# A change to a kernel

A Trainium2 kernel in Tile for eight cores. Each change is traced through the code before it is run; then its result is given, and at the end why.

## The inputs

From the reference program:

~~~python
kernel_name = 'mk_audio_tower_d1_tok_aud1d512_r4_cd9c0c'
~~~

The reference program's inputs, by name, type and shape, before any split over the cores:

~~~text
x: bfloat16 [4, 20000]
L0_tok_W: bfloat16 [48, 128]
L0_tok_b: bfloat16 [128]
L0_tok_effective_scale: bfloat16 [1]
L0_attn_q_real: bfloat16 [128]
L0_attn_q_imag: bfloat16 [128]
L0_attn_k_real: bfloat16 [128]
L0_attn_k_imag: bfloat16 [128]
L0_attn_v_real: bfloat16 [128]
L0_attn_v_imag: bfloat16 [128]
L0_ffn_W_router: bfloat16 [128, 8]
L0_ffn_W1: bfloat16 [8, 128, 512]
L0_ffn_b1: bfloat16 [8, 512]
L0_ffn_W2: bfloat16 [8, 512, 128]
L0_ffn_b2: bfloat16 [8, 128]
~~~

## The kernel

This version passes the check below.

~~~python
import re
import numpy as np
import ml_dtypes
import concourse.bass as bass
from concourse import mybir
F32 = mybir.dt.float32
BF16 = mybir.dt.bfloat16
ALU = mybir.AluOpType
ACT = mybir.ActivationFunctionType
AX = mybir.AxisListType
P = 104
HALF = 416
NK = 832
D = 128
E = 8
EPS = 1e-5
ORDER = """
S00 W1 hc0 S01 mx00 qc V1 mx01 V0 hc2 S10 vc0 mc0 S11 NT0 mx10 S20 vc2 nc0a mx11 hc3 T00 vc1 mx20 T01 ex00 S30
mc1 ex01 NT1 mx30 hc1 S21 PV0 nc1a mx21 T11 T10 rec0 mc2 ac0 ex11 W1 NT2 ex10 W1 bs0 S31 nc2a x2_0v ag0 PV1
ln0 mx31 sd0 T21 rs0 rec1 T20 mc3 ac1 XP0 ex21 NT3 W1 xc0v ex20 bs1 W1 lg0 F00 nc3a x2_1v ag1 PV2 ln1 ra0 rb0
rl00a T31 rc0 F01 sd1 rd0 rec2 XP1 F02 ex31 ac2 rl01a T30 re0 bs2 G00 x2_2v ex30 ag2 F03 xc1v rf0 cb0 rg0
rl02a G01 st00 lg1 rs1 PV3 ln2 ra1 rl03a F10 rb1 G02 st01 rs2 rc1 sd2 F07 rl10a rec3 XP2 G03 ac3 rd1 xc2v ctp0
rl07a bs3 F11 ctc0 lg2 st02 F12 rl11a ag3 re1 G10 st03 rl12a F04 ra2 G11 x2_3v rf1 ln3 rb2 cb1 sd3 F05 rg1 rs3
rc2 st10 bp0 XP3 rl04a ctp1 ba0 xc3a G12 ctc1 st11 lg3 rl05a F13 G04 st12 rd2 re2 F20 rl13a G05 st04 F06 rf2
rl20a ra3 G13 cb2 st05 rl06a F14 rb3 rg2 G20 st13 rl14a rc3 F21 G06 st20 rd3 re3 F15 rl21a st06 G07 rl15a F22
rf3 st07 cb3 G14 rl22a F30 rg3 st14 G21 ctp3 rl30a bp1 st21 G15 ba1 ctp2 ctc3 F31 ctc2 G30 st15 F23 rl31a st30
bp3 G22 rl23a F24 ba3 G31 st22 F16 rl24a G23 st31 rl16a F32 G24 st23 F33 rl32a st24 G16 F17 rl33a G32 st16
rl17a F34 G33 st32 F35 rl34a st33 G17 rl35a F25 st17 G34 rl25a F36 G35 st34 rl36a F37 st35 G25 rl37a F26 st25
G36 rl26a bp2 F27 st36 G37 rl27a ba2 G26 st37 W1 st26 G27 W1 st27
"""
def input_shard_spec():
    return {"x": (("core_a", "core_b"), None)}
def _consts():
    n = np.arange(128)
    th = 2 * np.pi * (np.outer(n, n) % 128) / 128
    c = np.cos(th) / np.sqrt(128)
    s = np.sin(th) / np.sqrt(128)
    return np.concatenate([c, s, -c], axis=1).astype(ml_dtypes.bfloat16)
I32 = mybir.dt.int32
def bc(ap, n):
    return bass.AP(ap.tensor, ap.offset, [*ap.ap, [0, n]])
def bc_mid(ap, n):
    a = list(ap.ap)
    return bass.AP(ap.tensor, ap.offset, [a[0], [0, n], *a[1:]])
def kernel(tc, ins, outs):
    nc = tc.nc
    v, sc, te, gp = nc.vector, nc.scalar, nc.tensor, nc.gpsimd
    with (
        tc.sbuf_pool(name="w", bufs=1) as w,
        tc.sbuf_pool(name="work", bufs=4) as wk,
        tc.psum_pool(name="ph", bufs=2) as ph,
        tc.psum_pool(name="py", bufs=2) as py,
        tc.psum_pool(name="pa", bufs=4) as pa,
        tc.manual_schedule(),
    ):
        body(tc, nc, v, sc, te, gp, ins, outs[0], w, wk, ph, py, pa)
def body(tc, nc, v, sc, te, gp, ins, out, w, wk, ph, py, pa):
    x = ins["x"]
    fil_src = {nm: ins["L0_attn_" + nm][:].unsqueeze(1) for nm in
               ["q_real", "k_real", "v_real", "q_imag", "k_imag", "v_imag"]}
    sc.preload_act_table_set("exp_and_others")
    wa = w.tile([128, D], BF16, name="wa")
    v.memset(wa[:], 0.0)
    sc.dma_start(out=wa[48:49, :], in_=ins["L0_tok_b"][:].unsqueeze(0))
    ident = w.tile([128, 128], BF16, name="ident")
    gp.memset(ident[:], 0.0)
    gp.affine_select(out=ident[:], in_=ident[:], compare_op=ALU.not_equal, fill=1.0, base=0,
                     pattern=[[-1, 128]], channel_multiplier=1)
    xr = w.tile([P, 2, 120], BF16, name="xr")
    x_ap = x[:, :]
    nc.sync.dma_start(out=xr[:], in_=bass.AP(x_ap.tensor, x_ap.offset, [[96, P], [9984, 2], [1, 120]]))
    nc.sync.dma_start(out=wa[0:48, :], in_=ins["L0_tok_W"][:, :])
    es = w.tile([P, 1], BF16, name="es")
    gp.dma_start(out=es[:], in_=bass.AP(ins["L0_tok_effective_scale"][:].tensor, 0, [[0, P], [1, 1]]))
    cst = w.tile([128, 384], BF16, name="cst")
    cdr = nc.inline_tensor(_consts(), name="consts_k")
    sc.dma_start(out=cst[:], in_=cdr[:, :])
    cm, sm, ncm = cst[:, 0:128], cst[:, 128:256], cst[:, 256:384]
    filb = w.tile([128, 6], BF16, name="filb")
    for i, nm in enumerate(["q_real", "k_real", "v_real", "q_imag", "k_imag", "v_imag"]):
        eng = (nc.sync, nc.sync, gp, sc, sc, gp)[i]
        eng.dma_start(out=filb[:, i : i + 1], in_=fil_src[nm])
    NPE = 4
    iden7 = w.tile([128, 128], BF16, name="iden7")
    gp.affine_select(out=iden7[:], in_=ident[:], compare_op=ALU.not_equal, fill=-1.0, base=-127,
                     pattern=[[0, 128]], channel_multiplier=1)
    w1r = w.tile([128, NPE, 512], BF16, name="w1r")
    w1 = w.tile([128, E, 512], BF16, name="w1")
    w1l = w.tile([127, E - NPE, 512], BF16, name="w1l")
    w2 = w.tile([128, E, 4, D], BF16, name="w2")
    w1_ap = ins["L0_ffn_W1"][:, :, :]
    for g in range(2):
        es_ = slice(2 * g, 2 * g + 2)
        nc.sync.dma_start(out=w1r[:, es_, :], in_=w1_ap[es_].rearrange("e c h -> c e h"))
    for g in range(2, 4):
        es_ = slice(2 * g, 2 * g + 2)
        nc.sync.dma_start(out=w1[0:127, es_, :], in_=w1_ap[es_, 0:127].rearrange("e c h -> c e h"))
        nc.sync.dma_start(
            out=w1l[:, 2 * g - NPE : 2 * g + 2 - NPE, :],
            in_=bass.AP(w1_ap.tensor, 2 * g * 65536 + 127 * 512, [[0, 127], [65536, 2], [1, 512]]),
        )
    nc.sync.dma_start(out=w1[127:128, :, :], in_=ins["L0_ffn_b1"][:, :].unsqueeze(0))
    for g in range(4):
        es_ = slice(2 * g, 2 * g + 2)
        nc.sync.dma_start(
            out=w2[:, es_], in_=ins["L0_ffn_W2"][:, :, :][es_].rearrange("e (k p) c -> p e k c", p=128)
        )
    wr = w.tile([128, E], BF16, name="wr")
    gp.dma_start(out=wr[:], in_=ins["L0_ffn_W_router"][:, :])
    wrl = w.tile([128, E], BF16, name="wrl")
    wr_ap = ins["L0_ffn_W_router"][:, :]
    gp.dma_start(out=wrl[:], in_=bass.AP(wr_ap.tensor, 127 * E, [[0, 128], [1, E]]))
    b2 = w.tile([128, D], BF16, name="b2")
    gp.memset(b2[:], 0.0)
    gp.dma_start(out=b2[0:E, :], in_=ins["L0_ffn_b2"][:, :])
    fz = w.tile([128, 512], BF16, name="fz")
    v.memset(fz[:], 0.0)
    segT = w.tile([128, NK], BF16, name="segT")
    v.memset(segT[:], 1.0)
    pidv = v.partition_id() % 2
    segS = w.tile([128, 896], BF16, name="segS")
    v.memset(segS[:], 0.0)
    bmat = w.tile([128, 49], BF16, name="bmat")
    v.memset(bmat[:], 0.0)
    wv = w.tile([128, D], BF16, name="wv")
    v.memset(wv[:], 0.0)
    vv = w.tile([128, 7, 132], BF16, name="vv")
    v.memset(vv[:, 0:6, 128:129], 1.0)
    v.memset(vv[:, 6, :], 0.0)
    v.memset(vv[0:64, 6, 128:129], 1.0)
    qt = w.tile([128, HALF], BF16, name="qt")
    x2 = w.tile([P, 4, D], BF16, name="x2")
    zt = w.tile([P, 4, 128], BF16, name="zt")
    cbt = w.tile([P, 4, 128], BF16, name="cbt")
    tie = w.tile([P, E], F32, name="tie")
    epst = w.tile([P, 1], F32, name="epst")
    wt = [None]
    def warm(n, cols=512):
        if wt[0] is None:
            wt[0] = pa.tile([128, 512], F32, name="warm", tag="t")
        for _ in range(n):
            te.matmul(wt[0][:, 0:cols], fz[:, 0:128], fz[:, 0:cols], start=True, stop=True)
    def filler(n):
        f = ph.tile([128, 512], F32, name="fillt", tag="t")
        for _ in range(n):
            te.matmul(f[:], fz[:, 0:128], fz[:], start=True, stop=True)
    warm(4)
    tt = w.tile([P, 6], F32, name="tt")
    sc.activation(tt[:, 0:1], es[:], ACT.Tanh)
    wsum = w.tile([49, 2], F32, name="wsum")
    wmu = w.tile([128, 2], BF16, name="wmu")
    v.memset(wmu[:], 0.0)
    wc = w.tile([49, D], BF16, name="wc")
    for h in range(2):
        ps = ph.tile([48, HALF], BF16, name="pseg", tag="t")
        for j in range(4):
            te.transpose(ps[:, j * P : (j + 1) * P], xr[:, h, 24 * j : 24 * j + 48], ident[0:P, 0:P])
        if h == 0:
            v.tensor_copy(segT[0:48, 0:HALF], ps[:])
        else:
            sc.copy(segT[0:48, HALF:NK], ps[:])
    warm(1, 304)
    v.tensor_reduce(wsum[:, 0:1], wa[0:49, :], AX.X, ALU.add)
    v.tensor_scalar(wsum[:, 1:2], wsum[:, 0:1], 1.0 / D, None, ALU.mult)
    v.tensor_scalar(wc[:], wa[0:49, :], wsum[:, 1:2], None, ALU.subtract)
    v.tensor_tensor(tt[:, 1:2], tt[:, 0:1], tt[:, 0:1], ALU.mult)
    v.tensor_scalar(tt[:, 3:4], tt[:, 0:1], 0.0, 2.0, ALU.is_ge, ALU.mult)
    v.tensor_scalar(tt[:, 1:2], tt[:, 1:2], 1e-30, None, ALU.max)
    v.tensor_scalar(tt[:, 3:4], tt[:, 3:4], 1.0, None, ALU.subtract)
    v.reciprocal(tt[:, 2:3], tt[:, 1:2])
    zp = [p_.tile([P, 2, D], F32, name=f"zp{i}", tag="t") for i, p_ in enumerate((ph, pa, pa, ph))]
    mp = pa.tile([P, 8, 2], F32, name="mp", tag="t")
    st = w.tile([P, 14, 8], F32, name="st")
    SS, U2, MEAN, VAR, EU, Y, A, S_, H, UN, TH, MM, R, RU = (st[:, i, :] for i in range(14))
    gm = w.tile([P, 3, 8], F32, name="gm")
    gown = w.tile([P, 3, 4], F32, name="gown")
    junk = w.tile([P, 6, D], BF16, name="junk")
    pw = py.tile([128, 49], BF16, name="pwt", tag="t")
    def zmm(o, i):
        te.matmul(o, segT[:, i * P : (i + 1) * P], wa[:], start=True, stop=True)
    for i in (0, 1, 2, 3, 6, 7, 4, 5):
        zmm(zp[i // 2][:, i % 2, :], i)
        if i == 7:
            te.transpose(pw[:], wc[:], ident[0:49, 0:49])
    bn = w.tile([P, 2, 6], F32, name="bn")
    bq = w.tile([P, 2, 2], F32, name="bq")
    for k in range(6):
        sc.activation(junk[:, k, :], zp[k // 2][:, k % 2, :], ACT.Square,
                      accum_out=SS[:, k : k + 1])
    for k in range(2):
        v.bn_stats(bn[:, k, :], zp[3][:, k, :])
    wct = w.tile([128, 49], BF16, name="wct")
    v.tensor_copy(wct[:], pw[:])
    bm = bn[:, :, 1:6:3]
    v.scalar_tensor_tensor(bq[:], bm, 64.0, bm, ALU.mult, ALU.mult)
    v.tensor_copy(wmu[0:49, 0:1], wsum[:, 1:2])
    v.tensor_tensor(bq[:], bq[:], bn[:, :, 2:6:3], ALU.add)
    v.tensor_tensor(wmu[0:49, 1:2], wsum[:, 1:2], wmu[0:49, 0:1], ALU.subtract)
    v.tensor_reduce(SS[:, 6:8], bq[:], AX.X, ALU.add)
    warm(1)
    pcs = py.tile([128, 3, 49], F32, name="pcsw", tag="t")
    te.matmul(pcs[:, 0, :], cm, wct[:], start=True, stop=True)
    te.matmul(pcs[:, 1, :], sm, wct[:], start=True, stop=True)
    te.matmul(pcs[:, 2, :], ncm, wct[:], start=True, stop=True)
    for i in range(8):
        te.matmul(mp[:, i, :], segT[:, i * P : (i + 1) * P], wmu[:], start=True, stop=True)
    t3 = w.tile([128, 3, 49], F32, name="t3")
    sc.copy(t3[:], pcs[:])
    gp.memset(zt[:], 0.0)
    gp.memset(cbt[:], 0.0)
    for e in range(E):
        gp.memset(tie[:, e : e + 1], e * 1e-6)
    gp.memset(epst[:], EPS)
    y = w.tile([128, 2, 3, 49], BF16, name="yfil")
    yt = w.tile([128, 2, 3, 98], F32, name="yt")
    for fs in (slice(0, 2), slice(2, 3)):
        n = fs.stop - fs.start
        for i, t in enumerate((t3[:, 0:2, :], t3[:, 1:3, :])):
            gp.tensor_tensor(yt[:, i, fs], bc_mid(t.rearrange("p a b -> p (a b)"), n),
                             bc(filb[:, 3 * i + fs.start : 3 * i + fs.stop], 98), ALU.mult)
        gp.tensor_tensor(
            y[:, :, fs].rearrange("p a f n -> p f a n"), yt[:, 0, fs].rearrange("p f (a n) -> p f a n", a=2),
            yt[:, 1, fs].rearrange("p f (a n) -> p f a n", a=2), ALU.add)
    gp.memset(segS[64:65, :], 1.0)
    wrp = w.tile([128, E], BF16, name="wrp")
    gp.tensor_tensor(wrp[:], wr[:], wrl[:], ALU.subtract)
    for e in range(NPE, E):
        gp.tensor_tensor(w1[0:127, e, :], w1[0:127, e, :], w1l[:, e - NPE, :], ALU.subtract)
    def w1pe(e):
        pc = ph.tile([127, 512], F32, name="pw1", tag="t")
        te.matmul(pc[:], iden7[:, 0:127], w1r[:, e, :], start=True, stop=True)
        sc.copy(w1[0:127, e, :], pc[:])
    w1pe(0)
    w1pe(1)
    warm(1)
    pidt = te.partition_id() % 2
    warm(1)
    v.tensor_scalar(U2, SS, tt[:, 1:2], 1e-30, ALU.mult, ALU.max)
    v.tensor_scalar(Y.bitcast(I32), U2.bitcast(I32), -0.5, 1597463007.0, ALU.mult, ALU.add)
    v.tensor_scalar(tt[:, 2:3], tt[:, 2:3], EPS, None, ALU.mult)
    v.tensor_tensor(A, Y, U2, ALU.mult)
    v.tensor_reduce(MEAN, mp[:], AX.X, ALU.add)
    v.tensor_tensor(tt[:, 4:5], tt[:, 0:1], tt[:, 3:4], ALU.mult)
    v.tensor_tensor(S_, A, Y, ALU.mult)
    v.tensor_tensor(VAR, MEAN, MEAN, ALU.mult)
    v.tensor_scalar(H, S_, 0.375, -1.25, ALU.mult, ALU.add)
    v.scalar_tensor_tensor(VAR, SS, 1.0 / D, VAR, ALU.mult, ALU.subtract)
    v.tensor_tensor(H, H, S_, ALU.mult)
    v.tensor_scalar(EU, U2, tt[:, 2:3], None, ALU.mult)
    v.scalar_tensor_tensor(UN, H, 1.875, A, ALU.add, ALU.mult)
    sc.activation(TH, UN, ACT.Tanh)
    sc.preload_act_table_set("natural_log_exp_and_others")
    v.memset(qt[:], 0.0)
    v.scalar_tensor_tensor(RU, H, 1.875, Y, ALU.add, ALU.mult)
    ps = py.tile([128, 2, 49], F32, name="ppq", tag="t")
    te.matmul(ps[:], cm, y[:, 0, 0:2, :], start=True, stop=False)
    te.matmul(ps[:], sm, y[:, 1, 0:2, :], start=False, stop=True)
    pqk = w.tile([128, 2, 49], BF16, name="pqk")
    w1pe(2)
    w1pe(3)
    Y2, A2, S2, H2, VM, YM = (w.tile([P, 8], F32, name=f"ch{i}")[:] for i in range(6))
    v.scalar_tensor_tensor(VM, TH, 0.996, VAR, ALU.min, ALU.mult)
    v.tensor_scalar(MM, TH, 0.996, tt[:, 3:4], ALU.min, ALU.mult)
    v.scalar_tensor_tensor(VM, TH, 0.996, VM, ALU.min, ALU.mult)
    G = gm[:, 0, :]
    v.scalar_tensor_tensor(G, RU, tt[:, 4:5], MM, ALU.mult, ALU.mult)
    v.tensor_tensor(VM, VM, EU, ALU.add)
    v.tensor_copy(pqk[:], ps[:])
    warm(1)
    pbm = py.tile([49, 49], F32, name="pb", tag="t")
    te.matmul(pbm[:], pqk[:, 0, :], pqk[:, 1, :], start=True, stop=True)
    v.tensor_tensor(gm[:, 1, :], G, MEAN, ALU.mult)
    v.tensor_scalar(Y2.bitcast(I32), VM.bitcast(I32), -0.5, 1597463007.0, ALU.mult, ALU.add)
    v.tensor_scalar(gm[:, 2, :], gm[:, 1, :], -1.0, None, ALU.mult)
    v.tensor_tensor(A2, Y2, VM, ALU.mult)
    v.tensor_tensor(YM, Y2, MM, ALU.mult)
    v.tensor_tensor(S2, A2, Y2, ALU.mult)
    v.tensor_scalar(bmat[0:49, :], pbm[:], float(1.0 / np.sqrt(128.0)), None, ALU.mult)
    v.tensor_copy(gown[:], gm[:].rearrange("p a (h j) -> p a h j", h=2)[:, :, bass.ds(pidv, 1), :]
                  .rearrange("p a o j -> p a (o j)"))
    v.tensor_scalar(H2, S2, 0.375, -1.25, ALU.mult, ALU.add)
    v.tensor_tensor(H2, H2, S2, ALU.mult)
    v.scalar_tensor_tensor(R, H2, 1.875, YM, ALU.add, ALU.mult)
    warm(1)
    pq = py.tile([P, 4, 49], F32, name="pq", tag="t")
    for j in range(4):
        te.matmul(pq[:, j, :], segT[:, bass.ds(pidt * HALF + j * P, P)], bmat[:], start=True, stop=True)
    pwv = py.tile([49, D], F32, name="pwv", tag="t")
    te.matmul(pwv[:], y[:, 0, 2, :], cm, start=True, stop=False)
    te.matmul(pwv[:], y[:, 1, 2, :], sm, start=False, stop=True)
    zown = ph.tile([P, 4, D], F32, name="zown", tag="t")
    for j in range(4):
        te.matmul(zown[:, j, :], segT[:, bass.ds(pidt * HALF + j * P, P)], wa[:], start=True, stop=True)
    warm(1)
    hres = w.tile([P, 4, D], F32, name="hres")
    def t_hc(j):
        sc.activation(hres[:, j, :], zown[:, j, :], ACT.Identity, bias=gown[:, 2, j : j + 1],
                      scale=gown[:, 0, j : j + 1])
    ws = w.tile([P, 2, 4, 49], BF16, name="ws")
    qs = w.tile([P, 4, 49], BF16, name="qs")
    xb = xr[:]
    r4 = R.rearrange("p (h j) -> p h j", h=2)
    sc.copy(ws[:, :, :, 48], r4)
    sc.copy(wv[0:49, :], pwv[:])
    rown = r4[:, bass.ds(pidv, 1), :].rearrange("p o j -> p (o j)")
    for h in range(2):
        xwin = bass.AP(xb.tensor, xb.offset + 120 * h, [xb.ap[0], [24, 4], [1, 48]])
        v.tensor_tensor(ws[:, h, :, 0:48], xwin, bc(r4[:, h, :], 48), ALU.mult)
        if h == 0:
            v.tensor_tensor(qs[:], pq[:], bc(rown, 49), ALU.mult)
    pqt = None
    for h in range(2):
        ps = pa.tile([49, HALF], BF16, name="pseg2", tag="t")
        for j in range(4):
            te.transpose(ps[:, j * P : (j + 1) * P], ws[:, h, j, :], ident[0:P, 0:P])
        if h == 0:
            v.tensor_copy(segS[0:49, 0:HALF], ps[:])
            v.tensor_copy(segS[0:49, NK:896], ps[:, 0:64])
            pqt = pa.tile([49, HALF], BF16, name="pqt", tag="t")
            for j in range(4):
                te.transpose(pqt[:, j * P : (j + 1) * P], qs[:, j, :], ident[0:P, 0:P])
            sc.copy(qt[0:49, 0:P], pqt[:, 0:P])
        else:
            sc.copy(segS[0:49, HALF:NK], ps[:])
    x2T = w.tile([128, 4, P], BF16, name="x2T")
    acc = w.tile([P, 4, D], F32, name="acc")
    CC = w.tile([P, 4, E], F32, name="cc")
    ct = w.tile([128, 4, P], BF16, name="ct")
    rt = w.tile([P, 4, 4, E], F32, name="rt")
    sm_ = w.tile([P, 4, 16], F32, name="small")
    pt, sb = {}, {}
    def t_qc():
        sc.copy(qt[0:49, P:HALF], pqt[:, P:HALF])
    def t_V(g):
        vp = pt["V", g] = py.tile([128, 4, D], F32, name="vp", tag="t")
        for i in range(4 if g == 0 else 3):
            c = 4 * g + i
            te.matmul(vp[:, i, :], segS[:, c * 128 : (c + 1) * 128], wv[:], start=True, stop=True)
    def t_vc(k):
        if k == 0:
            sc.copy(vv[:, 0:4, 0:D], pt["V", 0][:])
        elif k == 1:
            sc.copy(vv[:, 4:6, 0:D], pt["V", 1][:, 0:2, :])
        else:
            sc.copy(vv[0:64, 6, 0:D], pt["V", 1][0:64, 2, :])
    nmx = w.tile([P, 4, 2], F32, name="nmx")
    def t_S(j, h):
        s = pt["S", j, h] = pa.tile([P, HALF], F32, name="s", tag="t")
        te.matmul(s[:], qt[:, j * P : (j + 1) * P], segS[:, h * HALF : (h + 1) * HALF], start=True, stop=True)
    def t_mx(j, h):
        v.tensor_reduce(nmx[:, j, h : h + 1], pt["S", j, h][:], AX.X, ALU.max, negate=True)
    def t_mc(j):
        v.tensor_tensor(zt[:, j, 64:65], nmx[:, j, 0:1], nmx[:, j, 1:2], ALU.min)
    def t_NT(j):
        nt = pt["NT", j] = pa.tile([128, P], F32, name="nt", tag="t")
        te.matmul(nt[:], zt[:, j, :], ident[0:P, 0:P], start=True, stop=True)
    def copy(eng, o, i):
        if eng == "ACT":
            sc.copy(o, i)
        else:
            v.tensor_copy(o, i)
    def t_nc(j, eng="ACT"):
        copy(eng, qt[64:65, j * P : (j + 1) * P], pt["NT", j][64:65, :])
    def t_T(j, b):
        sT = pt["T", j, b] = pa.tile([128, 4, 128], F32, name="sT", tag="t")
        for i in range(4 - b):
            c = 4 * b + i
            te.matmul(sT[:, i, 0:P], segS[:, c * 128 : (c + 1) * 128], qt[:, j * P : (j + 1) * P],
                      start=True, stop=True)
    def t_ex(j, b):
        if ("pT", j) not in sb:
            sb["pT", j] = wk.tile([128, 7, P], BF16, name="pT")
        sc.activation(sb["pT", j][:, 4 * b : 7 if b else 4, :], pt["T", j, b][:, 0 : 4 - b, 0:P], ACT.Exp)
    def t_PV(j):
        op = pt["PV", j] = pa.tile([P, 129], F32, name="op", tag="t")
        for c in range(7):
            te.matmul(op[:], sb["pT", j][:, c, :], vv[:, c, 0:129], start=c == 0, stop=c == 6)
    def col(j, k, n=1):
        return sm_[:, j, k : k + n]
    def t_rec(j):
        v.reciprocal(col(j, 0), pt["PV", j][:, 128:129])
    def t_ac(j):
        v.scalar_tensor_tensor(acc[:, j, :], pt["PV", j][:, 0:D], col(j, 0), hres[:, j, :], ALU.mult, ALU.add)
    def t_bs(j):
        v.bn_stats(col(j, 1, 6), acc[:, j, :])
    def t_ag(j):
        v.bn_aggr(col(j, 7, 2), col(j, 1, 6))
    def t_ln(j):
        sc.activation(col(j, 9), col(j, 8), ACT.Ln, bias=epst[:, 0:1])
    def t_rs(j):
        sc.activation(col(j, 10), col(j, 9), ACT.Exp, scale=-0.5)
    def t_x2(j, eng="ACT"):
        (v if eng == "DVE" else gp).tensor_copy(x2[:, j, 0:127], acc[:, j, 0:127])
    def t_sd(j):
        sc.activation(x2[:, j, 127:128], col(j, 9), ACT.Exp, scale=0.5)
    def t_XP(j):
        pt["XP", j] = pa.tile([128, P], BF16, name="xp", tag="t")
        te.transpose(pt["XP", j][:], x2[:, j, :], ident[0:P, 0:P])
    def t_xc(j, eng="DVE"):
        copy(eng, x2T[:, j, :], pt["XP", j][:])
    def t_lg(j):
        pt["lg", j] = pa.tile([P, E], F32, name="lg", tag="t")
        te.matmul(pt["lg", j][:], x2T[:, j, :], wrp[:], start=True, stop=True)
    def t_ra(j):
        v.scalar_tensor_tensor(rt[:, j, 0], pt["lg", j][:], col(j, 10), tie[:], ALU.mult, ALU.subtract)
    def t_rb(j):
        v.max(rt[:, j, 1], rt[:, j, 0])
    def t_rc(j):
        v.tensor_scalar(rt[:, j, 2], rt[:, j, 0], rt[:, j, 1, 0:1], None, ALU.subtract)
    def t_rd(j):
        sc.activation(rt[:, j, 2], rt[:, j, 2], ACT.Exp)
    def t_re(j):
        v.scalar_tensor_tensor(rt[:, j, 3], rt[:, j, 0], rt[:, j, 1, 1:2], rt[:, j, 2], ALU.is_ge, ALU.mult,
                               accum_out=col(j, 11))
    def t_rf(j):
        v.reciprocal(col(j, 12), col(j, 11))
    def t_rg(j):
        v.tensor_scalar(CC[:, j], rt[:, j, 3], col(j, 12), col(j, 10), ALU.mult, ALU.mult)
    def t_cb(j):
        gp.tensor_scalar(cbt[:, j, 0:E], rt[:, j, 3], col(j, 12), None, ALU.mult)
    def t_ctp(j):
        pt["ct", j] = pa.tile([128, P], BF16, name="ctp", tag="t")
        te.transpose(pt["ct", j][:], cbt[:, j, :], ident[0:P, 0:P])
    def t_ctc(j):
        sc.copy(ct[:, j, :], pt["ct", j][:])
    def t_bp(j):
        pt["bp", j] = pa.tile([P, D], F32, name="bp", tag="t")
        te.matmul(pt["bp", j][:], ct[:, j, :], b2[:], start=True, stop=True)
    def t_ba(j):
        v.scalar_tensor_tensor(acc[:, j, :], pt["bp", j][:], gown[:, 1, j : j + 1], acc[:, j, :], ALU.add, ALU.add)
    fin = w.tile([P, 4, D], BF16, name="fin")
    def t_F(j, e):
        f = pt["F", j, e] = ph.tile([128, HALF], F32, name="hps", tag="t")
        for k in range(4):
            te.matmul(f[:, k * P : (k + 1) * P], w1[:, e, k * 128 : (k + 1) * 128], x2T[:, j, :],
                      start=True, stop=True)
    def t_rl(j, e, eng="ACT"):
        h = sb["h", j, e] = wk.tile([128, HALF], BF16, name="ht", bufs=4)
        if eng == "ACT":
            sc.activation(h[:], pt["F", j, e][:], ACT.Relu)
        else:
            v.tensor_scalar(h[:], pt["F", j, e][:], 0.0, None, ALU.max)
    def t_G(j, e):
        yp = pt["G", j, e] = py.tile([P, D], F32, name="yp", tag="t")
        for k in range(4):
            te.matmul(yp[:], sb["h", j, e][:, k * P : (k + 1) * P], w2[:, e, k, :], start=k == 0, stop=k == 3)
    def t_st(j, e):
        v.scalar_tensor_tensor(fin[:, j, :] if e == E - 1 else acc[:, j, :], pt["G", j, e][:],
                               CC[:, j, e : e + 1], acc[:, j, :], ALU.mult, ALU.add)
    tasks = dict(
        hc=t_hc, qc=t_qc, V=t_V, vc=t_vc, S=t_S, mx=t_mx, mc=t_mc, NT=t_NT, nc=t_nc, T=t_T, ex=t_ex, PV=t_PV,
        rec=t_rec, ac=t_ac, bs=t_bs, ag=t_ag, ln=t_ln, rs=t_rs, sd=t_sd, x2_=t_x2, XP=t_XP, xc=t_xc, lg=t_lg, ra=t_ra,
        rb=t_rb, rc=t_rc, rd=t_rd, re=t_re, rf=t_rf, rg=t_rg, cb=t_cb, ctp=t_ctp, ctc=t_ctc, bp=t_bp, ba=t_ba,
        F=t_F, rl=t_rl, G=t_G, st=t_st,
    )
    every = w.tile([P, 8, 4, D], BF16, name="every")
    o = out[:, :, :].rearrange("b (h p j) d -> p (b h) j d", h=2, j=4)
    with tc.collective(replica_groups=[list(range(8))], shared_outs=[every[:]], sems=4) as cc:
        recv = cc.sems
        done = set()
        for word in ORDER.split():
            name, args, eng = re.fullmatch(r"([A-Za-z]+(?:2_)?)(\d*)([av]?)", word).groups()
            kw = {"eng": {"a": "ACT", "v": "DVE"}[eng]} if eng else {}
            if name == "W":
                filler(int(args))
                continue
            tasks[name](*(int(c) for c in args), **kw)
            if name == "st" and args[1] == "7":
                j = int(args[0])
                inc = cc.remote_dma_broadcast_einops(
                    every[:, :, j, :], fin[:, j, :], remote_sem=recv[j], repeat="R p f -> S p R f"
                )
                cc.wait_inc(recv[j], inc, acquire=[every[:, :, j, :]])
                done.add(j)
                if j ^ 1 in done:
                    k = j & 2
                    nc.sync.dma_start(out=o[:, :, k : k + 2, :], in_=every[:, :, k : k + 2, :])
~~~

## The check

Each version is built for the chip and then run in the instruction-level simulator with its race detector on. The run must end, and the outputs must be finite and agree with the reference within bounds. A version can fail by a data race, a semaphore race, a deadlock, NaN or inf, wrong values, a read of memory that it has not written, or a refusal by the build. The simulator fills memory that was never written with NaN and refuses most reads of bytes that still belong to an earlier tile. Tile gives a tile its slot at its first write; tiles of one tag take their slots in the order in which the code first writes them, while other ready work may be reordered; a deadlock over slots is found when the kernel is built.

## Change 1, to the kernel above

~~~diff
--- before.py
+++ after.py
@@ -37,6 +37,7 @@
     s = np.sin(th) / np.sqrt(128)
     return np.concatenate([c, s, -c], axis=1).astype(ml_dtypes.bfloat16)
 I32 = mybir.dt.int32
+RC1, RC2 = 0.703952253, 2.38924456
 def bc(ap, n):
     return bass.AP(ap.tensor, ap.offset, [*ap.ap, [0, n]])
 def bc_mid(ap, n):
@@ -80,7 +81,8 @@
     for i, nm in enumerate(["q_real", "k_real", "v_real", "q_imag", "k_imag", "v_imag"]):
         eng = (nc.sync, nc.sync, gp, sc, sc, gp)[i]
         eng.dma_start(out=filb[:, i : i + 1], in_=fil_src[nm])
-    NPE = 4
+    filf = w.tile([128, 2], F32, name="filf")
+    NPE = 3
     iden7 = w.tile([128, 128], BF16, name="iden7")
     gp.affine_select(out=iden7[:], in_=ident[:], compare_op=ALU.not_equal, fill=-1.0, base=-127,
                      pattern=[[0, 128]], channel_multiplier=1)
@@ -89,15 +91,13 @@
     w1l = w.tile([127, E - NPE, 512], BF16, name="w1l")
     w2 = w.tile([128, E, 4, D], BF16, name="w2")
     w1_ap = ins["L0_ffn_W1"][:, :, :]
-    for g in range(2):
-        es_ = slice(2 * g, 2 * g + 2)
-        nc.sync.dma_start(out=w1r[:, es_, :], in_=w1_ap[es_].rearrange("e c h -> c e h"))
-    for g in range(2, 4):
-        es_ = slice(2 * g, 2 * g + 2)
-        nc.sync.dma_start(out=w1[0:127, es_, :], in_=w1_ap[es_, 0:127].rearrange("e c h -> c e h"))
+    nc.sync.dma_start(out=w1r[:, 0:1, :], in_=w1_ap[0:1].rearrange("e c h -> c e h"))
+    nc.sync.dma_start(out=w1r[:, 1:3, :], in_=w1_ap[1:3].rearrange("e c h -> c e h"))
+    for lo, hi in ((3, 5), (5, 8)):
+        nc.sync.dma_start(out=w1[0:127, lo:hi, :], in_=w1_ap[lo:hi, 0:127].rearrange("e c h -> c e h"))
         nc.sync.dma_start(
-            out=w1l[:, 2 * g - NPE : 2 * g + 2 - NPE, :],
-            in_=bass.AP(w1_ap.tensor, 2 * g * 65536 + 127 * 512, [[0, 127], [65536, 2], [1, 512]]),
+            out=w1l[:, lo - NPE : hi - NPE, :],
+            in_=bass.AP(w1_ap.tensor, lo * 65536 + 127 * 512, [[0, 127], [65536, hi - lo], [1, 512]]),
         )
     nc.sync.dma_start(out=w1[127:128, :, :], in_=ins["L0_ffn_b1"][:, :].unsqueeze(0))
     for g in range(4):
@@ -170,8 +170,8 @@
     v.reciprocal(tt[:, 2:3], tt[:, 1:2])
     zp = [p_.tile([P, 2, D], F32, name=f"zp{i}", tag="t") for i, p_ in enumerate((ph, pa, pa, ph))]
     mp = pa.tile([P, 8, 2], F32, name="mp", tag="t")
-    st = w.tile([P, 14, 8], F32, name="st")
-    SS, U2, MEAN, VAR, EU, Y, A, S_, H, UN, TH, MM, R, RU = (st[:, i, :] for i in range(14))
+    st = w.tile([P, 13, 8], F32, name="st")
+    SS, U2, MEAN, VAR, EU, Y, A, S_, UN, TH, MM, R, RU = (st[:, i, :] for i in range(13))
     gm = w.tile([P, 3, 8], F32, name="gm")
     gown = w.tile([P, 3, 4], F32, name="gown")
     junk = w.tile([P, 6, D], BF16, name="junk")
@@ -204,18 +204,23 @@
     te.matmul(pcs[:, 2, :], ncm, wct[:], start=True, stop=True)
     for i in range(8):
         te.matmul(mp[:, i, :], segT[:, i * P : (i + 1) * P], wmu[:], start=True, stop=True)
+    gp.tensor_copy(filf[:], filb[:, 3:5])
     t3 = w.tile([128, 3, 49], F32, name="t3")
+    y = w.tile([128, 2, 3, 49], BF16, name="yfil")
+    yt = w.tile([128, 2, 3, 98], F32, name="yt")
     sc.copy(t3[:], pcs[:])
+    for f in range(2):
+        sc.activation(yt[:, 1, f, :], pcs[:, 1:3, :].rearrange("p a b -> p (a b)"), ACT.Identity, scale=filf[:, f : f + 1])
     gp.memset(zt[:], 0.0)
     gp.memset(cbt[:], 0.0)
     for e in range(E):
         gp.memset(tie[:, e : e + 1], e * 1e-6)
     gp.memset(epst[:], EPS)
-    y = w.tile([128, 2, 3, 49], BF16, name="yfil")
-    yt = w.tile([128, 2, 3, 98], F32, name="yt")
     for fs in (slice(0, 2), slice(2, 3)):
         n = fs.stop - fs.start
         for i, t in enumerate((t3[:, 0:2, :], t3[:, 1:3, :])):
+            if i == 1 and n == 2:
+                continue
             gp.tensor_tensor(yt[:, i, fs], bc_mid(t.rearrange("p a b -> p (a b)"), n),
                              bc(filb[:, 3 * i + fs.start : 3 * i + fs.stop], 98), ALU.mult)
         gp.tensor_tensor(
@@ -231,34 +236,31 @@
         te.matmul(pc[:], iden7[:, 0:127], w1r[:, e, :], start=True, stop=True)
         sc.copy(w1[0:127, e, :], pc[:])
     w1pe(0)
-    w1pe(1)
-    warm(1)
+    warm(2)
     pidt = te.partition_id() % 2
     warm(1)
     v.tensor_scalar(U2, SS, tt[:, 1:2], 1e-30, ALU.mult, ALU.max)
-    v.tensor_scalar(Y.bitcast(I32), U2.bitcast(I32), -0.5, 1597463007.0, ALU.mult, ALU.add)
+    v.tensor_scalar(Y.bitcast(I32), U2.bitcast(I32), -0.5, 1595932665.0, ALU.mult, ALU.add)
     v.tensor_scalar(tt[:, 2:3], tt[:, 2:3], EPS, None, ALU.mult)
     v.tensor_tensor(A, Y, U2, ALU.mult)
     v.tensor_reduce(MEAN, mp[:], AX.X, ALU.add)
-    v.tensor_tensor(tt[:, 4:5], tt[:, 0:1], tt[:, 3:4], ALU.mult)
+    v.scalar_tensor_tensor(tt[:, 4:5], tt[:, 0:1], -RC1, tt[:, 3:4], ALU.mult, ALU.mult)
     v.tensor_tensor(S_, A, Y, ALU.mult)
     v.tensor_tensor(VAR, MEAN, MEAN, ALU.mult)
-    v.tensor_scalar(H, S_, 0.375, -1.25, ALU.mult, ALU.add)
     v.scalar_tensor_tensor(VAR, SS, 1.0 / D, VAR, ALU.mult, ALU.subtract)
-    v.tensor_tensor(H, H, S_, ALU.mult)
     v.tensor_scalar(EU, U2, tt[:, 2:3], None, ALU.mult)
-    v.scalar_tensor_tensor(UN, H, 1.875, A, ALU.add, ALU.mult)
-    sc.activation(TH, UN, ACT.Tanh)
+    v.scalar_tensor_tensor(UN, S_, RC2, A, ALU.subtract, ALU.mult)
+    sc.activation(TH, UN, ACT.Tanh, scale=-RC1)
     sc.preload_act_table_set("natural_log_exp_and_others")
     v.memset(qt[:], 0.0)
-    v.scalar_tensor_tensor(RU, H, 1.875, Y, ALU.add, ALU.mult)
+    v.scalar_tensor_tensor(RU, S_, RC2, Y, ALU.subtract, ALU.mult)
     ps = py.tile([128, 2, 49], F32, name="ppq", tag="t")
     te.matmul(ps[:], cm, y[:, 0, 0:2, :], start=True, stop=False)
     te.matmul(ps[:], sm, y[:, 1, 0:2, :], start=False, stop=True)
     pqk = w.tile([128, 2, 49], BF16, name="pqk")
+    w1pe(1)
     w1pe(2)
-    w1pe(3)
-    Y2, A2, S2, H2, VM, YM = (w.tile([P, 8], F32, name=f"ch{i}")[:] for i in range(6))
+    Y2, A2, S2, VM, YM = (w.tile([P, 8], F32, name=f"ch{i}")[:] for i in range(5))
     v.scalar_tensor_tensor(VM, TH, 0.996, VAR, ALU.min, ALU.mult)
     v.tensor_scalar(MM, TH, 0.996, tt[:, 3:4], ALU.min, ALU.mult)
     v.scalar_tensor_tensor(VM, TH, 0.996, VM, ALU.min, ALU.mult)
@@ -270,17 +272,13 @@
     pbm = py.tile([49, 49], F32, name="pb", tag="t")
     te.matmul(pbm[:], pqk[:, 0, :], pqk[:, 1, :], start=True, stop=True)
     v.tensor_tensor(gm[:, 1, :], G, MEAN, ALU.mult)
-    v.tensor_scalar(Y2.bitcast(I32), VM.bitcast(I32), -0.5, 1597463007.0, ALU.mult, ALU.add)
+    v.tensor_scalar(Y2.bitcast(I32), VM.bitcast(I32), -0.5, 1595932665.0, ALU.mult, ALU.add)
     v.tensor_scalar(gm[:, 2, :], gm[:, 1, :], -1.0, None, ALU.mult)
     v.tensor_tensor(A2, Y2, VM, ALU.mult)
-    v.tensor_tensor(YM, Y2, MM, ALU.mult)
+    v.scalar_tensor_tensor(YM, Y2, -RC1, MM, ALU.mult, ALU.mult)
     v.tensor_tensor(S2, A2, Y2, ALU.mult)
     v.tensor_scalar(bmat[0:49, :], pbm[:], float(1.0 / np.sqrt(128.0)), None, ALU.mult)
-    v.tensor_copy(gown[:], gm[:].rearrange("p a (h j) -> p a h j", h=2)[:, :, bass.ds(pidv, 1), :]
-                  .rearrange("p a o j -> p a (o j)"))
-    v.tensor_scalar(H2, S2, 0.375, -1.25, ALU.mult, ALU.add)
-    v.tensor_tensor(H2, H2, S2, ALU.mult)
-    v.scalar_tensor_tensor(R, H2, 1.875, YM, ALU.add, ALU.mult)
+    v.scalar_tensor_tensor(R, S2, RC2, YM, ALU.subtract, ALU.mult)
     warm(1)
     pq = py.tile([P, 4, 49], F32, name="pq", tag="t")
     for j in range(4):
@@ -309,6 +307,8 @@
         if h == 0:
             v.tensor_tensor(qs[:], pq[:], bc(rown, 49), ALU.mult)
     pqt = None
+    v.tensor_copy(gown[:], gm[:].rearrange("p a (h j) -> p a h j", h=2)[:, :, bass.ds(pidv, 1), :]
+                  .rearrange("p a o j -> p a (o j)"))
     for h in range(2):
         ps = pa.tile([49, HALF], BF16, name="pseg2", tag="t")
         for j in range(4):
~~~

### Trace

1. The hunks, in order.
- New constants `RC1, RC2`.
- New SBUF tile `filf` [128, 2] F32; `NPE` goes from 4 to 3, which resizes `w1r` and `w1l`.
- The `L0_ffn_W1` loads are recut: `w1r` in 0:1 and 1:3, `w1`/`w1l` in (3,5) and (5,8).
- `st` goes from 14 rows to 13, without `H`.
- `gp.tensor_copy` fills `filf`; `y` and `yt` are created earlier; two ACT activations read PSUM `pcs` and write `yt[:, 1, f, :]`; the matching gp multiply is skipped.
- `w1pe` calls change from 0,1 then 2,3 to 0 then 1,2 (`ph` tag "t"); one more `warm` matmul count is merged.
- The rsqrt chain changes: new magic number, one factor instead of a quadratic, signs moved into `tt[:, 4:5]`, the Tanh scale and `YM`.
- The `gown` copy moves to after the `ws`/`qs` products.

2. W1 coverage. `w1r` is [128, 3, 512], filled by `w1r[:, 0:1, :]` and `w1r[:, 1:3, :]`. With lo=3, hi=5 the loop writes `w1[0:127, 3:5]` and `w1l[:, 0:2]`. With lo=5, hi=8 it writes `w1[0:127, 5:8]` and `w1l[:, 2:5]`. `w1l` has E − NPE = 5 entries, so 0..4 are all written. The offset `lo * 65536 + 127 * 512` is row 127 of expert lo, and the count `hi - lo` is 2 then 3, reaching expert 7. The last element read is 7·65536 + 65024 + 511 = 524287, the final element of 8·65536. Nothing is out of bounds.

3. Is every expert of `w1` made once? `w1pe(0)`, `w1pe(1)`, `w1pe(2)` write experts 0..2. `for e in range(NPE, E)` subtracts for 3..7, with index `e - NPE` running 0..4. Row 127 still comes from the `L0_ffn_b1` DMA. `F03` now reads an expert made by gp rather than by PE and ACT, but `w1[0:127, 3, :]` is traced long before `F03`. This closes.

4. Space: `w1r` loses one 512-element BF16 slice (1024 bytes) and `w1l` gains one. `st` loses 32 bytes, one `ch` tile of 32 bytes goes, and `filf` adds 8 bytes before padding. Growth is negligible. PSUM tiles are unchanged in shape.

5. Slots of `ph` (two): pseg, pseg, zp0, zp3, pw1(0), pw1(1), pw1(2), zown. Could removing one deadlock? pw1(0) waits for the Squares on zp0. pw1(1) waits for zp3, read by the last two zp `bn_stats` on DVE. pw1(2) waits for the ACT copy of pw1(0). `zown` waits for the ACT copy of pw1(1), which stands behind Tanh on ACT. Tanh needs `UN`, which needs `SS` and the `tt` values, none of which depends on `zown`. No cycle.

6. `filf`. `gp.tensor_copy(filf[:], filb[:, 3:5])` reads columns 3 and 4. The list is q_real, k_real, v_real, q_imag, k_imag, v_imag, so these are q_imag and k_imag, loaded by `eng.dma_start(out=filb[:, i : i + 1], ...)` on the ACT queue well before. Both columns are written. SBUF to SBUF on GpSimd with BF16 to F32 is within its reach: no PSUM operand.

7. The ACT products. `pcs[:, 1:3, :]` is 98 contiguous F32 per partition; the scale is a [128, 1] F32 SBUF operand, which the Trainium skill's ScalarE page allows as a per-partition pointer. For f=0 and f=1 the result is sin and −cos parts times filter column 3+f. The old gp line used `t3[:, 1:3, :]`, a copy of the same `pcs`, with `filb[:, 3:5]` broadcast over 98. The values are the same. Identity is already used by `t_hc`; it is filler in the sets.

8. Does anything collide on the `pcs` bank? Its writers are three PE matmuls. Its readers are `sc.copy(t3[:], pcs[:])` and the two activations, all ACT. The next user of that `py` slot is `pbm` (pw slot 0, pcs slot 1, ppq slot 0, pb slot 1), whose first write waits on all readers of `pcs`. The bank is serialized by dependencies.

9. Could gp and ACT wait on each other? ACT's first product waits for gp's `filf` copy; that copy waits only on DMAs already issued. gp's add reading `yt[:, 1, fs]` waits for ACT. On gp, `filf` stands before the memsets and the add, so the chain is gp → ACT → gp with no loop. ACT's `sc.copy(t3...)` precedes the products and needs only PE.

10. `continue` is taken for i=1, n=2 only. For slice(0,2), i=0 writes `yt[:, 0, 0:2]` and ACT has written `yt[:, 1, 0:2]`. For slice(2,3) both i write on gp, n=1. Every element read by the two adds is written, and `yt`/`y` exist before the activations name them.

11. `st` names: SS, U2, MEAN, VAR, EU, Y, A, S_, UN, TH, MM, R, RU is 13, equal to `range(13)`. `Y2, A2, S2, VM, YM` is 5, equal to `range(5)`. `H` and `H2` have no remaining reader in the body; the only uses were the removed lines.

12. Signs. Let f = RC1·(RC2 − s), s = U2·Y². `UN` = (S_ − RC2)·A is −f·A/RC1; Tanh with `scale=-RC1` sees f·A, positive, about sqrt(U2). `RU` = −f·Y/RC1. `tt[:, 4:5]` is −RC1·tt0·tt3. Then `G` = RU·tt4·MM = f·Y·tt0·tt3·MM, as before. `YM` = −RC1·Y2·MM and `R` = (S2 − RC2)·YM = f·Y2·MM, positive sign as before. The negations pair exactly.

13. Is the seed right? 1595932665 is 0x5F1FFFF9, as 0x5F200000 is 1595932672. In fp32 the addend rounds by 7, and rounding steps near 10^9 are 64, tiny against a 2^23 mantissa. For input 1.0: bits 1065353216, half 532676608, seed bits 1063256064 = 0x3F600000, Y = 0.875. s = 0.765625, f = 0.703952·1.623620 = 1.142950, product 1.00008. For input 2.0: seed bits 1059061760 = 0x3F200000, Y = 0.625, s = 0.78125, f = 1.131951, product 0.707469 against 0.707107, an error of 5.1e-4. For input 1.5: bits 1069547520, seed bits 1061158912 = 0x3F400000, Y = 0.75, s = 0.84375, f = 1.087954, product 0.815966 against 0.816497, −6.5e-4. These are below BF16 rounding of `ws`, `qs` and `x2`, near 2e-3 to 4e-3.

14. Could that error disturb the output more? `TH` is clamped at 0.996 as before, so saturated rows keep that factor. `R` scales the score and value inputs, then is rounded to BF16. Router near-ties could flip for a token, but BF16 noise already exceeds this error. The bounds are not printed; a failure here is possible, not indicated.

15. `gown`. Its readers are `t_hc` (bias, scale) and `t_ba`, both run from `ORDER`, after the moved copy. It reads `gm` rows 0..2, all written earlier on DVE, none overwritten. Moving it does not put a reader ahead of it.

16. Weighing. No race, cycle, unwritten read or illegal operand was met. The riskiest new access is the pair of ACT writes to `yt[:, 1, f, :]` read by gp; it is closed by the `filf` copy and both activations standing before the gp add, with tracked tile dependencies. The residual risk is the coarser rsqrt against unseen bounds. The forecast is a pass.

Verdict before the run: it passes the check (chance of passing: 90 in 100).

### Result

The version passed the check.

## Why change 1 passed

A near version read memory that it had not written, or went out of bounds:

~~~text
concourse.bass_interp.WorkerFailure: Worker process crashed during simulation: 1 (exit code 1), 2 (exit code 1), 3 (exit code 1), 4 (exit code 1), 5 (exit code 1), 6 (exit code 1), 7 (exit code 1), 8 (exit code 1)
Worker 1 raised RuntimeError: Attempt to read data for sbuf tensor filf_134 (id: 12) accessed memory that's uninitialized
(The other workers' errors are in this exception's `raised`, and on stderr.)
~~~

From that version to this one:

~~~diff
--- before.py
+++ after.py
@@ -205,4 +205,5 @@
     for i in range(8):
         te.matmul(mp[:, i, :], segT[:, i * P : (i + 1) * P], wmu[:], start=True, stop=True)
+    gp.tensor_copy(filf[:], filb[:, 3:5])
     t3 = w.tile([128, 3, 49], F32, name="t3")
     y = w.tile([128, 2, 3, 49], BF16, name="yfil")
@@ -211,5 +212,4 @@
     for f in range(2):
         sc.activation(yt[:, 1, f, :], pcs[:, 1:3, :].rearrange("p a b -> p (a b)"), ACT.Identity, scale=filf[:, f : f + 1])
-    gp.tensor_copy(filf[:], filb[:, 3:5])
     gp.memset(zt[:], 0.0)
     gp.memset(cbt[:], 0.0)
~~~

The easiest place to break is the new scale operand. ACT now runs `sc.activation(yt[:, 1, f, :], ..., ACT.Identity, scale=filf[:, f : f + 1])`, and `filf` has one writer: `gp.tensor_copy(filf[:], filb[:, 3:5])` on another engine. In the passing version that copy stands in the code above both activations. The dependency tracking works from accesses in the order in which the code makes them, so each activation gets a wait on the gp copy. The copy in turn follows the DMAs that load q_imag and k_imag.

The near version has the same lines with the copy below the `for f in range(2)` loop. There the activations meet a tile with no earlier writer, so nothing makes ACT wait. The copy becomes a later write, which has to follow the read. The message names that tile: `sbuf tensor filf_134` "accessed memory that's uninitialized". It does not print the reading instruction; the two activations are the only readers in the code. The ordering rule comes from the language description, and the failure from the message.

The new rsqrt also holds. Its signs cancel through `scale=-RC1`, `tt[:, 4:5]` and `YM`, and the sampled relative errors stay below 7e-4.

Behaviour on a chip: not run.

The trace in hindsight. The forecast was right. Step 6 names the bytes and the writer of `filf`, and step 9 has "ACT's first product waits for gp's `filf` copy", which is the ordering that the near version loses. Neither step says outright that this wait exists because the copy is written above the activations; step 16 comes closest, placing all three before the gp add. Step 14 left open whether the coarser rsqrt fits bounds that are not printed; the result settles that for the checked inputs.

To carry over. When a change gives an instruction a new operand tile filled by another engine, check that the filling line stands above the first reader in the code: Tile derives the wait from that order, and a reader placed first gets none.
